# A change to a kernel

A Trainium2 kernel in raw Bass. Each change is traced through the code before it is run; then its result is given, and at the end why.

## The inputs

From the reference program:

~~~python
kernel_name = 'mk_prb_d1_jaxref_r8_77c25b'
~~~

The reference program's inputs, by name, type and shape:

~~~text
L0_attn_source: float32 [32, 256, 128]
L0_attn_Wq: float32 [16, 128, 64]
L0_attn_bq: float32 [16, 64]
L0_attn_Wk: float32 [16, 128, 64]
L0_attn_bk: float32 [16, 64]
L0_attn_Wv: float32 [16, 128, 64]
L0_attn_bv: float32 [16, 64]
L0_attn_Wc: float32 [1024, 128]
L0_attn_bc: float32 [128]
L0_ffn_gate_w: float32 [8, 128]
L0_ffn_gate_b: float32 [8]
L0_ffn_w1: float32 [8, 256, 128]
L0_ffn_b1: float32 [8, 256]
L0_ffn_w3: float32 [8, 256, 128]
L0_ffn_b3: float32 [8, 256]
L0_ffn_w2: float32 [8, 128, 128]
L0_ffn_b2: float32 [8, 128]
L0_ffn_sw1: float32 [256, 128]
L0_ffn_sb1: float32 [256]
L0_ffn_sw3: float32 [256, 128]
L0_ffn_sb3: float32 [256]
L0_ffn_sw2: float32 [128, 128]
L0_ffn_sb2: float32 [128]
~~~

## The kernel

This version passes the check below. Parts that the changes do not touch are left out, as marked.

~~~python
from contextlib import ExitStack
import numpy as np
import concourse.bass as bass
from concourse import mybir
ALU = mybir.AluOpType
ACT = mybir.ActivationFunctionType
AX = mybir.AxisListType
F32 = mybir.dt.float32
F32R = mybir.dt.float32r
I32 = mybir.dt.int32
U32 = mybir.dt.uint32
P = 128
H, DK = 16, 64
PAIRS = H // 2
DS = 4
E = 8
NE = E + 1
LIMIT = 7.0
ALPHA = 1.702
EPS = 1e-5
MASKED = -1e30
GROUP = 4
XS = 3
HALVES = 2
FIRST_R, END_R = 7, 31
D_PER_SEQ = DS - 1
class Duo:
    def __init__(self, k, end):
        self.b, self.d = divmod(k, DS)
        there = 0 <= k < DS * end
        self.shared = there and self.d == 0
        self.routed = there and self.d > 0 and FIRST_R <= self.b < END_R
        self.there = self.shared or self.routed
        if self.there:
            self.n = self.b + D_PER_SEQ * min(max(self.b - FIRST_R, 0), END_R - FIRST_R) + self.d
        if self.routed:
            self.r = D_PER_SEQ * (self.b - FIRST_R) + self.d - 1
def seq_added_at(k, end):
    if k == DS * (end - 1) + 2:
        return end - 2
    return k // DS - 2 if k % DS == 0 and 0 <= k // DS - 2 < end - 2 else None
def duo_added_at(k, end):
    u = Duo(k - 3 if k >= DS * (END_R - 1) + 4 else k - 4, end)
    return u if u.routed else None
def order_of_adds(end):
    of_tile, of_seq, n = {}, {}, 0
    for k in range(DS * end + 3):
        b = seq_added_at(k, end)
        if b is not None:
# ... lines 50 to 57 left out
def build(nc, source, Wq, bq, Wk, bk, Wv, bv, Wc, bc, gate_w, gate_b, w1, b1, w3, b3, w2, b2,
          sw1, sb1, sw3, sb3, sw2, sb2, out):
    B, L, D = source.shape
    assert D == P and L == 2 * P
    KT = L // P
    TILES = B * KT
    TOKENS = TILES * P
    GROUPS = TILES // GROUP
    HT = TILES // HALVES
    RT = 2 * HT + E
    RD = RT // 2
    assert RD * HALVES == D_PER_SEQ * (END_R - FIRST_R)
    SCALE = float(DK) ** -0.5
    QCOLS = [L - P * kt for kt in range(KT)]
    QOFF = [sum(QCOLS[:kt]) for kt in range(KT)]
    SW = sum(QCOLS)
    HALF_SEQS = B // HALVES
    LAST = DS * B
    STATS_FIRST = 3
    STATS_PARTS = [slice(0, 2 * GROUP * STATS_FIRST), slice(2 * GROUP * STATS_FIRST, TILES)]
    SMALL, CONSTS = 4, 9
    ROW = P - 1
    RT_CHOSEN, RT_COUNTED, RT_FIRST, RT_STEPS = 21, 37, 43, 52
# ... lines 81 to 84 left out
    xnT_dram = nc.dram_tensor("xnT_dram", (B, P, 2 * L), F32).ap()
    xn_dram = nc.dram_tensor("xn_dram", (TOKENS + P, P), F32).ap()
    sum_dram = nc.dram_tensor("sum_dram", (TOKENS + P, P), F32).ap()
    slots_dram = [nc.dram_tensor(f"slots_dram{h}", (P * RT, 2), I32).ap() for h in range(HALVES)]
    ctx = ExitStack()
    with ctx:
        def sb(name, shape, dt=F32):
            return ctx.enter_context(nc.sbuf_tensor(name, shape, dt))
        def ps(name):
            return ctx.enter_context(nc.psum_tensor(name, [P, 512], F32))
        def sem(name):
            return ctx.enter_context(nc.semaphore(name))
# ... lines 97 to 99 left out
        before = sb("before", [P, P], F32R)
# ... lines 101 to 103 left out
        w13 = [sb(f"w13{part}", [P, NE * 4 * P], F32R) for part in range(2)]
        w2T = sb("w2T", [P, NE * P])
        wc = sb("wc", [P, PAIRS, P])
        gateT = sb("gateT", [P, 2, E], F32R)
# ... lines 108 to 165 left out
        act_a = sb("act_a", [P, 2, 2, P])
        aT = sb("aT", [P, 2, 2, P])
        yu = sb("yu", [P, 3, 2, P])
        p_qk, p_v, p_sa, p_sb, p_sk, p_o, p_acc, p_h = [ps(n) for n in
            ("p_qk", "p_v", "p_sa", "p_sb", "p_sk", "p_o", "p_acc", "p_h")]
        p_s = [p_sa, p_sb]
        zeroed = sem("zeroed")
# ... lines 173 to 233 left out
        v_scaled = sem("v_scaled")
        av_done = sem("av_done")
        heads_ready = sem("heads_ready")
        wc_done = sem("wc_done")
        y_ready = sem("y_ready")
        added = sem("added")
        xu_in = [sem(f"xu_in{i}") for i in range(2)]
# ... lines 241 to 264 left out
        def at(table, k, first=0):
            return table.index(k) + first if k in table else None
        def group_at(k):
            return at(group_turns, k, 1)
        def gates_before(k):
            return 1 + sum(t + 1 < k for t in group_turns)
        def summed_at(k):
            late = group_at(k - 2) if k % DS == 1 else None
            now = group_at(k - 1) if k % DS else None
            return [g for g in (late, now) if g is not None]
        def w13_before(k):
            return 1 + sum(t < k for t in w13_turns)
        def w2_before(k):
            return 1 + sum(t < k for t in w2_turns)
        def duo(k):
            return Duo(k, B)
        def units_to(k):
            return 2 * sum(duo(x).there for x in range(k + 1))
        def scatters_at(h, k):
            if h == 0:
                return (4 if k in group_turns else 6 if k < 26 else 8) if 15 <= k <= 26 else 0
            return (3, 1, 2, 1)[k % DS] if k >= DS * FIRST_R + 1 else 0
        def w13_raw(e):
            return raw[:, 3 if e == E else 2 + e % 2, 0:4 * P].rearrange("p (w u d) -> p w u d", w=2, u=2)
        w2_raw = raw[:, 0, :].rearrange("p (e f) -> p e f", e=E)
        sw2_raw, gate_raw = raw_first[:, 0, :], raw_first[0:E, 1, :]
        def stats_at(k):
            return STATS_FIRST + k if 0 <= k < GROUPS // 2 - STATS_FIRST else None
        score_parts = [[(0, 0, 0), (1, 0, 0)], [(0, 1, 0), (1, 1, 0)], [(0, 0, 1), (0, 1, 1)], [(1, 0, 1), (1, 1, 1)]]
        def weight_of_tile(t):
            return slots[:, t, 1:2].bitcast(F32)
        def normalise(eng, g):
            eng.wait_ge(rstd_done, 2 if g < 2 * STATS_FIRST else 4)
            eng.wait_ge(xg_in[g % 2], 16 * (g // 2 + 1))
            eng.memset(xg[:, g % 2, :, ROW:P], 1.0)
            for t in range(GROUP):
                n = g * GROUP + t
                ins = eng.tensor_scalar(xg[:, g % 2, t, 0:ROW], xg[:, g % 2, t, 0:ROW], moments[:, n, 0:1], rstd[:, n:n + 1],
                                        ALU.add, ALU.mult)
            ins.then_inc(xn_done[g > 0], 1)
        qkv_banks = [(p_qk, p_v), (p_o, p_acc), (p_qk, p_v)]
        block = ctx.enter_context(nc.Block())
        @block.sync
        def _(sp):
            def load_x(g):
                sp.dma_start(xg[:, g % 2], x_rows[g * GROUP * P:(g + 1) * GROUP * P].rearrange("(t p) d -> p t d", p=P)).then_inc(xg_in[g % 2], 16)
# ... lines 311 to 319 left out
            def load_w13(e):
                for w, (routed, shared) in enumerate(((w1, sw1), (w3, sw3))):
                    src = routed[e] if e < E else shared
                    sp.dma_start(w13_raw(e)[:, w], src.rearrange("(u p) d -> p u d", p=P)).then_inc(raw_13_in[1 if e == E else e % 2], 16)
# ... lines 324 to 338 left out
            def store_xn(g):
                sp.wait_ge(xn_done[g > 0], max(g, 1))
                sp.dma_start(xn_dram[g * GROUP * P:(g + 1) * GROUP * P].rearrange("(t p) d -> p t d", p=P), xg[:, g % 2]).then_inc(xn_stored[g % 2], 16)
            def store_xnT(g):
                sp.wait_ge(xnT_lo, g + 1)
                for part in range(2):
                    n = GROUP // KT
                    dst = xnT_dram[g * n:(g + 1) * n].rearrange("s p (a l) -> p s a l", a=2)[:, :, part]
                    sp.dma_start(dst, xnT[part][:, g % 2].bitcast(F32).rearrange("p (s l) -> p s l", l=L)).then_inc(xnT_stored[g % 2], 16)
            def load_seq(b, par):
                sp.dma_start(xT[par][:, :, :].bitcast(F32).rearrange("p a l -> p (a l)"),
                             xnT_dram[b:b + 1].rearrange("s p n -> (s p) n")).then_inc(xT_in[par], 16)
            def copy_out(lo, hi):
                def rows(t):
                    return t[lo:hi].rearrange("(a r) d -> a (r d)", a=P)
                sp.dma_start(rows(out_rows), rows(sum_dram)).then_inc(out_stored, 16)
            def load_slots(h):
                sp.wait_ge(scattered[h], 16 * 2 * HT)
                sp.dma_start(slots[:, h * RT:(h + 1) * RT, :].rearrange("p j c -> p (j c)"),
                             slots_dram[h].rearrange("(p j) c -> p (j c)", p=P)).then_inc(slots_in[h], 16)
# ... lines 359 to 365 left out
            def init_sum(k):
                lo, hi = k * TOKENS // 4, (k + 1) * TOKENS // 4
                sp.dma_start(sum_dram[lo:hi].rearrange("(a r) d -> a (r d)", a=P), x_rows[lo:hi].rearrange("(a r) d -> a (r d)", a=P)).then_inc(sum_init, 16)
            def dstep(k):
                b, d = divmod(k, DS)
                g = group_at(k)
                if g is not None:
                    if g + 1 < GROUPS:
                        sp.wait_ge(xnT_done, g)
                        sp.wait_ge(xn_stored[(g - 1) % 2], 16 * ((g - 1) // 2 + 1))
                        load_x(g + 1)
                    store_xn(g)
                g = group_at(k - 1)
                if g is not None:
                    store_xnT(g)
                if k in range(3, 7):
                    init_sum(k - 3)
                e = at(w13_turns, k)
                if e is not None and e + 2 < E:
                    sp.wait_ge(wT_done, e + 2)
                    load_w13(e + 2)
                if k == DS * FIRST_R - 8:
                    sp.dma_start(b2_all[:, :], b2.rearrange("e (a d) -> a (e d)", a=1).to_broadcast([P, E * P])).then_inc(bias_in, 16)
                if k == DS * FIRST_R - 2:
                    load_slots(0)
                if k == DS * (FIRST_R + 10):
                    load_slots(1)
                if k == DS * (HALF_SEQS + 4):
                    need = max(adds_of_tile[RD - 1, 1], adds_of_seq[HALF_SEQS - 1]) + 1
                    sp.wait_ge(added, 16 * need)
                    copy_out(0, TOKENS // HALVES)
                if d == DS - 1 and b + 2 < B:
                    sp.wait_ge(v_proj, k + 1)
                    g = (b + 2) // (GROUP // KT)
                    sp.wait_ge(xnT_stored[g % 2], 32 * (g // 2 + 1))
                    load_seq(b + 2, b % 2)
            for k in range(LAST):
                dstep(k)
            sp.wait_ge(added, 16 * adds)
            sp.dma_start(last_sum[:, :, :], sum_dram[END_R * L:TOKENS].rearrange("(t p) d -> p t d", p=P)).then_inc(last_in, 16)
            copy_out(TOKENS // HALVES, END_R * L)
            sp.wait_ge(y_ready, B)
            sp.dma_start(out_rows[END_R * L:TOKENS].rearrange("(t p) d -> p t d", p=P), yout[(B - 1) % 2][:, :, :]).then_inc(out_stored, 16)
            sp.wait_ge(out_stored, 48)
        @block.gpsimd
        def _(pool):
# ... lines 412 to 428 left out
            pool.iota(tile_no[:, :], [[1, RT]], base=0, channel_multiplier=0,
                      allow_small_or_imprecise_dtypes=True).then_inc(consts, 1)
            empty = slots[:, 0:RT, :]
            pool.iota(empty[:, :, 0], [[0, RT]], base=TOKENS, channel_multiplier=1).then_inc(consts, 1)
# ... lines 433 to 463 left out
            def gather(u, i):
                t = 2 * u.r + i
                if t % RT == 0:
                    pool.wait_ge(slots_in[t // RT], 16)
                if u.r >= 2 and i == 0:
                    pool.wait_ge(xuT_done, u.r - 1)
                pool.indirect_dma_start(out=xu[:, u.r % 2, i, :], out_offset=None, in_=xn_dram[:, :],
                                        in_offset=bass.IndirectOffsetOnAxis(ap=slots[:, t, 0:1].bitcast(U32), axis=0)).then_inc(xu_in[u.r % 2], 16)
            def before_add(n):
                if n == 0:
                    pool.wait_ge(sum_init, 16 * 6)
                else:
                    pool.wait_ge(added, 16 * n)
            def add_tile(u, i):
                pool.wait_ge(yu_ready, 2 * u.r + i + 1)
                before_add(adds_of_tile[u.r, i])
                pool.indirect_dma_start(out=sum_dram[:, :], out_offset=bass.IndirectOffsetOnAxis(ap=slots[:, 2 * u.r + i, 0:1].bitcast(U32), axis=0),
                                        in_=yu[:, u.r % 3, i, :], in_offset=None, compute_op=ALU.add).then_inc(added, 16)
            def add_seq(b):
                pool.wait_ge(y_ready, b + 1)
                before_add(adds_of_seq[b])
                pool.dma_start(sum_dram[b * L:(b + 1) * L].rearrange("(t p) d -> p t d", p=P), yout[b % 2][:, :, :],
                               accum_op=ALU.add).then_inc(added, 16)
            def dstep(k):
                g = group_at(k)
                if g is not None:
                    normalise(pool, g)
                e = at(w13_turns, k + 1)
                if e:
                    fix_w13(e)
                if seq_added_at(k, B) is not None:
                    add_seq(seq_added_at(k, B))
                for i in range(2):
                    if duo(k + 2).routed:
                        gather(duo(k + 2), i)
                    if i == 1:
                        scatter_slots(1, k, 0, min(1, scatters_at(1, k)))
                    if duo_added_at(k, B):
                        add_tile(duo_added_at(k, B), i)
                scatter_slots(1, k, 1, scatters_at(1, k))
                scatter_slots(0, k, 0, scatters_at(0, k))
            for k in range(LAST + 3):
                dstep(k)
        @block.scalar
        def _(act):
            def load_stats(g):
                if g >= XS:
                    act.wait_ge(stats_done, g - XS + 1)
                act.dma_start(xs[:, g % XS], x_rows[g * 2 * GROUP * P:(g + 1) * 2 * GROUP * P].rearrange("(t p) d -> p t d", p=P)).then_inc(xs_in[g % XS], 16)
            def split_w13(e, bank):
                act.wait_ge(wT_done, 1 if e == E else e + 2)
                for w in range(2):
                    ins = act.activation(w13[0][:, (4 * e + 2 * w) * P:(4 * e + 2 * w + 2) * P].rearrange("p (two j) -> p two j", two=2),
                                         bank[:, 2 * P * w:2 * P * (w + 1)].rearrange("p (j two) -> p two j", two=2), ACT.Copy)
                ins.then_inc(wT_hi, 1)
            def halve_w2(e, n, bank, k):
                act.wait_ge(w2T_done, k)
                act.activation(w2T[:, e * P:(e + n) * P], bank[:, 0:n * P], ACT.Copy, scale=0.5).then_inc(w2T_ready, 1)
            def take_root(part):
                act.wait_ge(moments_done, part + 1)
                cols = STATS_PARTS[part]
                act.activation(rstd[:, cols], rstd[:, cols], ACT.Sqrt).then_inc(std_done, 1)
# ... lines 526 to 536 left out
            def split_xnT(g):
                bank = p_h if g else p_sk
                act.wait_ge(xnT_done, g + 1)
                if g >= 2:
                    act.wait_ge(xnT_stored[g % 2], 32 * (g // 2))
                act.activation(xnT[0][:, g % 2, :], bank[:, :], ACT.Copy).then_inc(xnT_hi, 1)
            def qk_evac(k, x):
                if k >= LAST:
                    return
                bank = (p_qk, p_v)[x]
# ... lines 547 to 551 left out
            def exps(k, part):
                if k >= LAST:
                    return
                if part == 0 and k >= 2:
                    act.wait_ge(av_done, k - 1)
                    act.wait_ge(rdenom_done, k - 1)
# ... lines 558 to 564 left out
            def heads_evac(k):
                if not 0 <= k < LAST:
                    return
                act.wait_ge(av_done, k + 1)
                if k >= 2:
                    act.wait_ge(wc_done, k - 1)
                act.activation(headsT[:, k % 2, :], p_o[:, :], ACT.Copy).then_inc(heads_ready, 1)
            def split_xu(u):
                act.wait_ge(xuT_done, u.r + 1)
                act.wait_ge(h_done, 2 * u.n)
                act.activation(xuT[0][:, :, :].rearrange("p i d -> p (i d)"), p_o[:, L:2 * L], ACT.Copy).then_inc(xuT_hi, 1)
            def copy_h3(u, i):
                act.wait_ge(h_done, 2 * u.n + i + 1)
                act.activation(h3[:, i, :], p_h[:, 2 * P:4 * P], ACT.Copy).then_inc(h3_ready, 1)
            def tanh(u):
                act.wait_ge(g_ready, u.n + 1)
                act.activation(th[:, :, :], gmin[:, :, :], ACT.Tanh, scale=ALPHA / 2).then_inc(tanh_done, 1)
            def evac_aT(u, other):
                act.wait_ge(aT_done, u.n + 1)
                if other.routed:
                    act.wait_ge(xuT_done, other.r + 1)
                if u.n >= 2:
                    act.wait_ge(out_done, u.n - 1)
                act.activation(aT[:, u.n % 2].rearrange("p i d -> p (i d)"), p_o[:, 0:L], ACT.Copy).then_inc(aT_ready, 1)
            def weigh(u):
                act.wait_ge(out_done, u.n + 1)
                for i in range(2):
                    if u.r >= 3:
                        act.wait_ge(added, 16 * (adds_of_tile[u.r - 3, i] + 1))
                    act.activation(yu[:, u.r % 3, i, :], p_qk[:, i * P:(i + 1) * P], ACT.Copy, scale=weight_of_tile(2 * u.r + i)).then_inc(y_weighed, 1)
            def dstep(k):
                u = duo(k)
                if duo(k - 3).routed:
                    weigh(duo(k - 3))
                if group_at(k - 1) is not None:
                    split_xnT(group_at(k - 1))
                if u.there:
                    copy_h3(u, 0)
                heads_evac(k - 2)
                qk_evac(k + 1, 0)
                qk_evac(k + 1, 1)
                exps(k, 0)
                if stats_at(k - 1) == GROUPS // 2 - 1:
                    take_root(1)
                exps(k, 1)
                if u.there:
                    copy_h3(u, 1)
                if duo(k - 1).there:
                    evac_aT(duo(k - 1), duo(k + 1))
                if duo(k + 1).routed:
                    split_xu(duo(k + 1))
                if at(w13_turns, k) is not None:
                    split_w13(at(w13_turns, k), p_o)
                if at(w2_turns, k) is not None:
                    halve_w2(4 * at(w2_turns, k), 4, p_o, at(w2_turns, k) + 2)
                exps(k, 2)
                exps(k, 3)
                if u.there:
                    tanh(u)
                g = stats_at(k - 1)
                if g is not None and g + XS < GROUPS // 2:
                    load_stats(g + XS)
                h = at(max_at, k)
                if h is not None:
                    act.wait_ge(gate_sub, h + 1)
                    act.activation(score[:, :, :], score[:, :, :], ACT.Exp).then_inc(gate_exp, 1)
# ... lines 631 to 636 left out
            qk_evac(0, 1)
            for k in range(LAST + 2):
                dstep(k)
        @block.tensor
        def _(pe):
            def three(dst, stat, mov, start, stop, **kw):
                pe.matmul(dst, stat[0], mov[0], start=start, stop=False, **kw)
                pe.matmul(dst, stat[1], mov[0], start=False, stop=False, **kw)
                return pe.matmul(dst, stat[0], mov[1], start=False, stop=stop, **kw)
            def turn_w13(e, bank):
                pe.wait_ge(raw_13_fixed, 1 if e == E else e + 2)
                for w in range(2):
                    for u in range(2):
                        ins = pe.transpose(bank[:, (2 * w + u) * P:(2 * w + u + 1) * P], w13_raw(e)[:, w, u, :], ident[:, :])
                ins.then_inc(wT_done, 1)
            def turn_w2(k):
                pe.wait_ge(raw_w2_in, 16)
                for e in range(4):
                    ins = pe.transpose(p_o[:, e * P:(e + 1) * P], w2_raw[:, 4 * k + e, :], ident[:, :])
                ins.then_inc(w2T_done, 1)
# ... lines 657 to 661 left out
            for i in range(3):
# ... lines 663 to 665 left out
                for k, bank in enumerate(qkv_banks[i]):
                    ins = pe.matmul(bank[:, :], pivot[:, :], raw[:, i, 512 * k:512 * (k + 1)], start=True, stop=True)
                ins.then_inc(qkv_turned, 1)
            turn_w13(E, p_sa)
# ... lines 670 to 672 left out
            pe.transpose(p_h[:, P:P + E], gate_raw, ident[0:E, 0:E]).then_inc(w2T_done, 1)
            def turn_xn(g, k):
                bank = p_h if g else p_sk
                pe.wait_ge(xn_done[g > 0], max(g, 1))
                if g:
                    pe.wait_ge(logits_ready, g)
                    pe.wait_ge(hgl_done, units_to(k))
                for h in range(HALVES):
                    if k > count_at[h]:
                        pe.wait_ge(rt, RT_STEPS * h + RT_COUNTED)
                for t in range(GROUP):
                    ins = pe.transpose(bank[:, t * P:(t + 1) * P], xg[:, g % 2, t, :], ident[:, :])
                ins.then_inc(xnT_done, 1)
            def gate(g, k):
                pe.wait_ge(xnT_lo, g + 1)
                pe.wait_ge(hgl_done, units_to(k))
                for t in range(GROUP):
                    cols = slice(t * P, (t + 1) * P)
                    dst = p_h[:, 2 * t * E:2 * (t + 1) * E]
                    pe.matmul(dst, xnT[0][:, g % 2, cols], gateT[:, :, :].rearrange("p a e -> p (a e)"),
                              start=True, stop=False, skip_group_check=True)
                    ins = pe.matmul(dst[:, 0:E], xnT[1][:, g % 2, cols], gateT[:, 0, :], start=False, stop=True, skip_group_check=True)
                ins.then_inc(gate_done, 1)
            def count_tokens(h, k):
                pe.wait_ge(hgl_done, units_to(k))
                pe.wait_ge(logits_ready, gates_before(k))
                pe.wait_ge(rt, RT_STEPS * h + RT_CHOSEN)
                m = chosen[:, :, :].rearrange("p t e -> p (t e)")
                pe.matmul(p_h[:, 0:HT * E], before[:, :], m, start=True, stop=True, skip_group_check=True)
                pe.matmul(p_h[:, HT * E:2 * HT * E], ones[:, :], m, start=True, stop=True, skip_group_check=True).then_inc(counted, 1)
            def project_qk(k, x):
                if k >= LAST:
                    return
                b, d = divmod(k, DS)
                par = b % 2
                bank = (p_qk, p_v)[x]
                if (d, x) == (0, 0):
                    if b < 2:
                        pe.wait_ge(first_xT, 4)
                    else:
                        pe.wait_ge(xT_in[par], 16 * (b // 2))
                if x == 0:
                    if k >= 1:
                        pe.wait_ge(qk_ready, 2 * k - 1)
                    u = duo(k - 4)
                    if u.routed:
                        pe.wait_ge(y_weighed, 2 * u.r + 2)
                elif k >= 2:
                    pe.wait_ge(v_scaled, k - 1)
                for j in range(2):
                    cols = slice((2 * d + x) * P, (2 * d + x + 1) * P)
                    ins = three(bank[:, j * L:(j + 1) * L], [w[:, j, cols] for w in wqkv],
                                [xT[par][:, part, :] for part in range(2)], start=True, stop=True)
                ins.then_inc(qk_proj, 1)
            def scores(k):
                if k >= LAST:
                    return
                def first_keys(x, hh):
                    rows = slice(DK * hh, DK * (hh + 1))
                    return pe.matmul(p_s[hh][:, x * L:(x + 1) * L], qk[rows, x, 1, 0:P], qk[rows, x, 0, :],
                                     start=True, stop=True, skip_group_check=True)
                def second_keys(x, hh):
                    rows = slice(DK * hh, DK * (hh + 1))
                    return pe.matmul(p_sk[:, (2 * hh + x) * P:(2 * hh + x + 1) * P], qk[rows, x, 1, P:L], qk[rows, x, 0, P:L],
                                     start=True, stop=True, skip_group_check=True)
                pe.wait_ge(qk_ready, 2 * k + 2)
                if k >= 1:
                    pe.wait_ge(masked, 4 * k)
                first_keys(0, 0)
                second_keys(0, 1)
                second_keys(1, 1).then_inc(scores_second, 1)
                first_keys(1, 0).then_inc(scores_first[0], 1)
                first_keys(0, 1)
                pe.wait_ge(scores_second, 2 * k + 1)
                second_keys(0, 0)
                first_keys(1, 1).then_inc(scores_first[1], 1)
                second_keys(1, 0).then_inc(scores_second, 1)
            def project_v(k):
                if k >= LAST:
                    return
                b, d = divmod(k, DS)
                if k + 1 < LAST:
                    pe.wait_ge(qk_ready, 2 * (k + 1) + 2)
                else:
                    pe.wait_ge(v_scaled, k)
                cols = slice(d * 2 * P, (d + 1) * 2 * P)
                for kt in range(KT):
                    dst = p_v[:, kt * 2 * P:(kt + 1) * 2 * P]
                    ins = three(dst, [xT[b % 2][:, part, kt * P:(kt + 1) * P] for part in range(2)],
                                [w[:, 2, cols] for w in wqkv], start=True, stop=True)
                ins.then_inc(v_proj, 1)
            def values(k):
                if not 0 <= k < LAST:
                    return
                pe.wait_ge(v_scaled, k + 1)
                if duo(k).there:
                    pe.wait_ge(aT_ready, duo(k).n + 1)
                if duo(k + 2).routed:
                    pe.wait_ge(xuT_lo, duo(k + 2).r + 1)
                if k + 1 in w13_turns:
                    pe.wait_ge(wT_lo, w13_before(k + 2))
                if k + 1 in w2_turns:
                    pe.wait_ge(w2T_ready, w2_before(k + 2))
                for x in range(2):
                    for kt in range(KT):
                        for hh in range(2):
                            rows = slice(DK * hh, DK * (hh + 1))
                            ins = pe.matmul(p_o[rows, x * L + kt * P:(x + 1) * L], vs[:, k % 2, kt, x * P + DK * hh:x * P + DK * (hh + 1)],
                                            probs[:, k % 2, x, hh, QOFF[kt]:QOFF[kt] + QCOLS[kt]],
                                            start=(kt == 0), stop=(kt == KT - 1), skip_group_check=True)
                ins.then_inc(av_done, 1)
            def out_projection(k):
                if not 0 <= k < LAST:
                    return
                b, d = divmod(k, DS)
                pe.wait_ge(heads_ready, k + 1)
                if d == 0 and b:
                    pe.wait_ge(y_ready, b)
                for x in range(2):
                    for tt in range(KT):
                        ins = pe.matmul(p_acc[:, tt * P:(tt + 1) * P], headsT[:, k % 2, x * L + tt * P:x * L + (tt + 1) * P], wc[:, 2 * d + x, :],
                                        start=(d == 0 and x == 0 and tt == 0), stop=False, skip_group_check=True)
                ins.then_inc(wc_done, 1)
            expert = {}
            def load_experts(u):
                if u.r % RD == 0:
                    pe.wait_ge(rt, RT_STEPS * (u.r // RD + 1))
                for i in range(2):
                    expert[u.r % 3, i] = pe.value_load(tile_expert[0:1, 2 * u.r + i:2 * u.r + i + 1], min_val=0, max_val=E - 1)
            def unit_in(u, i, k):
                if u.n or i:
                    pe.wait_ge(hgl_done, 2 * u.n + i)
                if i == 0 and k <= DS * FIRST_R:
                    pe.wait_ge(logits_ready, gates_before(k))
                    if group_at(k - 1) is not None:
                        pe.wait_ge(xnT_lo, group_at(k - 1) + 1)
                    for h in range(HALVES):
                        if k > count_at[h]:
                            pe.wait_ge(rt, RT_STEPS * h + RT_COUNTED)
                if u.shared:
                    stat = [xT[u.b % 2][:, part, i * P:(i + 1) * P] for part in range(2)]
                    w = [w[:, E * 4 * P:] for w in w13]
                else:
                    pe.wait_ge(xuT_lo, u.r + 1)
                    stat = [xuT[part][:, i, :] for part in range(2)]
                    where = bass.ds(expert[u.r % 3, i] * (4 * P), 4 * P)
                    w = [w[:, where] for w in w13]
                three(p_h[:, :], stat, w, start=True, stop=True).then_inc(h_done, 1)
            def unit_turn(u):
                pe.wait_ge(a_ready, u.n + 1)
                for i in range(2):
                    ins = pe.transpose(p_o[:, i * P:(i + 1) * P], act_a[:, u.n % 2, i, :], ident[:, :])
                ins.then_inc(aT_done, 1)
            def turn_xu(u):
                pe.wait_ge(xu_in[u.r % 2], 32 * (u.r // 2 + 1))
                for i in range(2):
                    ins = pe.transpose(p_o[:, L + i * P:L + (i + 1) * P], xu[:, u.r % 2, i, :], ident[:, :])
                ins.then_inc(xuT_done, 1)
            def unit_out(u, k):
                pe.wait_ge(aT_ready, u.n + 1)
                if u.shared:
                    for i in range(2):
                        ins = pe.matmul(p_acc[:, i * P:(i + 1) * P], aT[:, u.n % 2, i, :], w2T[:, E * P:], start=False, stop=False,
                                        skip_group_check=True)
                    ins.then_inc(out_done, 1)
                    return
                if k + 1 < LAST:
                    pe.wait_ge(qk_ready, 2 * (k + 1) + 1)
                where = [bass.ds(expert[u.r % 3, i] * P, P) for i in range(2)]
                for i in range(2):
                    ins = pe.matmul(p_qk[:, i * P:(i + 1) * P], aT[:, u.n % 2, i, :], w2T[:, where[i]], start=True, stop=True, skip_group_check=True)
                ins.then_inc(out_done, 1)
            def dstep(k):
                u = duo(k)
                if u.routed:
                    load_experts(u)
                scores(k)
                values(k - 2)
                for h in range(HALVES):
                    if k == count_at[h]:
                        count_tokens(h, k)
                if u.there:
                    unit_in(u, 0, k)
                project_qk(k + 1, 0)
                project_qk(k + 1, 1)
                if u.there:
                    unit_in(u, 1, k)
                if group_at(k - 1) is not None and k % DS:
                    gate(group_at(k - 1), k)
                if k in w13_turns:
                    pe.wait_ge(heads_ready, k - 1)
                    turn_w13(at(w13_turns, k), p_o)
                if k in w2_turns:
                    pe.wait_ge(heads_ready, k - 1)
                    turn_w2(at(w2_turns, k))
                out_projection(k - 2)
                if duo(k - 1).there or duo(k + 1).routed:
                    pe.wait_ge(heads_ready, k - 1)
                if duo(k - 1).there:
                    unit_turn(duo(k - 1))
                if duo(k + 1).routed:
                    turn_xu(duo(k + 1))
                project_v(k)
                if duo(k - 2).there:
                    unit_out(duo(k - 2), k)
                if group_at(k - 1) is not None and k % DS == 0:
                    gate(group_at(k - 1), k)
                if group_at(k) is not None:
                    turn_xn(group_at(k), k)
            turn_xn(0, 0)
            pe.wait_ge(weights_ready, 2)
            pe.wait_ge(qkv_bias_in, 32)
            project_qk(0, 0)
            project_qk(0, 1)
            pe.wait_ge(weights_ready, 3)
            gate(0, -1)
            pe.wait_ge(small_in, 16 * SMALL)
            for k in range(LAST + 2):
                dstep(k)
        @block.vector
        def _(dve):
            dve.memset(zeros[:, :], 0.0).then_inc(zeroed_dve, 1)
            dve.memset(ones[:, :].bitcast(F32), 1.0)
            for e in range(E):
                dve.memset(first_key[:, e:e + 1], float(E - e))
            dve.memset(restart[:, :, 1:], 1.0)
            dve.memset(restart[:, :, 0:1], 0.0).then_inc(weights_ready, 1)
            dve.wait_ge(qkv_bias_raw_in, 16 * 3)
            dve.tensor_copy(qkv_bias[1][:, :], qkv_bias[0][:, :]).then_inc(qkv_bias_hi, 1)
            dve.wait_ge(qkv_bias_hi, 1)
            dve.tensor_tensor(qkv_bias[2][:, :], qkv_bias[0][:, :], qkv_bias[1][:, :].bitcast(F32), ALU.subtract).then_inc(qkv_bias_lo, 1)
            dve.wait_ge(bias13_turned, 1)
            dve.tensor_copy(b13T[:, :, :, :], p_sb[:, 0:4 * NE].rearrange("p (u w e) -> p w u e", u=2, w=2)).then_inc(b13T_ready, 1)
            dve.wait_ge(consts, 5)
            dve.tensor_copy(before[:, :], before_f[:, :])
            def statistics(g):
                dve.wait_ge(xs_in[g % XS], 16 * (g // XS + 1))
                for t in range(2 * GROUP):
                    ins = dve.bn_stats(stats[:, g % XS, t, :], xs[:, g % XS, t, :])
                ins.then_inc(stats_done, 1)
                dve.wait_ge(stats_done, g + 1)
                for t in range(2 * GROUP):
                    ins = dve.bn_aggr(moments[:, 2 * GROUP * g + t, :], stats[:, g % XS, t, :])
                return ins
            def add_eps(part):
                dve.wait_ge(rstd_done, 2 * part + 1)
                cols = STATS_PARTS[part]
                dve.tensor_scalar(moments[:, cols, 0], moments[:, cols, 0], -1.0, None, ALU.mult)
                dve.tensor_scalar(rstd[:, cols], moments[:, cols, 1], EPS, None, ALU.add).then_inc(moments_done, 1)
            def invert_std(part):
                dve.wait_ge(std_done, part + 1)
                cols = STATS_PARTS[part]
                dve.reciprocal(rstd[:, cols], rstd[:, cols]).then_inc(rstd_done, 1)
                dve.wait_ge(rstd_done, 2 * part + 2)
            def split_w13(e, bank):
                dve.wait_ge(wT_hi, 1 if e == E else e + 2)
                for w in range(2):
                    def halves(t):
                        return t[:, (4 * e + 2 * w) * P:(4 * e + 2 * w + 2) * P].rearrange("p (two j) -> p two j", two=2)
                    ins = dve.tensor_tensor(halves(w13[1]), bank[:, 2 * P * w:2 * P * (w + 1)].rearrange("p (j two) -> p two j", two=2),
                                            halves(w13[0]).bitcast(F32), ALU.subtract)
                ins.then_inc(wT_lo, 1)
            for g in range(STATS_FIRST):
                ins = statistics(g)
            ins.then_inc(rstd_done, 1)
            add_eps(0)
            invert_std(0)
            normalise(dve, 0)
            for i in range(3):
                dve.wait_ge(qkv_hi, i + 1)
                for k, bank in enumerate(qkv_banks[i]):
                    cols = slice(512 * k, 512 * (k + 1))
                    ins = dve.tensor_tensor(wqkv[1][0:ROW, i, cols], bank[0:ROW, :], wqkv[0][0:ROW, i, cols].bitcast(F32), ALU.subtract)
                ins.then_inc(weights_ready if i == 2 else qkv_lo, 1)
            def split_xnT(g):
                dve.wait_ge(xnT_hi, g + 1)
                if g >= 2:
                    dve.wait_ge(xnT_stored[g % 2], 32 * (g // 2))
                dve.tensor_tensor(xnT[1][:, g % 2, :], (p_h if g else p_sk)[:, :], xnT[0][:, g % 2, :].bitcast(F32), ALU.subtract).then_inc(xnT_lo, 1)
            steps_done = [0]
            def then(ins):
                steps_done[0] += 1
                ins.then_inc(rt, 1)
                dve.wait_ge(rt, steps_done[0])
            def over_experts(t):
                return t[:, :].unsqueeze(2).to_broadcast([P, HT, E])
            def subtract_max(h):
                lg = logits[:, h * HT:(h + 1) * HT, :]
                dve.wait_ge(logits_ready, GROUPS // HALVES * (h + 1))
                then(dve.tensor_reduce(red[0][:, :], lg, AX.X, ALU.max))
                dve.tensor_tensor(score[:, :, :], lg, over_experts(red[0]), ALU.subtract).then_inc(gate_sub, 1)
            def gate_softmax(h):
                dve.wait_ge(consts, CONSTS)
                dve.wait_ge(gate_exp, h + 1)
                then(dve.tensor_reduce(red[0][:, :], score[:, :, :], AX.X, ALU.add))
                then(dve.reciprocal(red[1][:, :], red[0][:, :]))
                then(dve.tensor_tensor(score[:, :, :], score[:, :, :], over_experts(red[1]), ALU.mult))
                then(dve.tensor_tensor(ranked[:, :, :], score[:, :, :], gate_bb[:, :].unsqueeze(1).to_broadcast([P, HT, E]), ALU.add))
            def choose(h, c):
                keys = first_key[:, :].unsqueeze(1).to_broadcast([P, HT, E])
                then(dve.tensor_reduce(red[0][:, :], ranked[:, :, :], AX.X, ALU.max))
                then(dve.tensor_tensor(scratch[:, :, :], ranked[:, :, :], over_experts(red[0]), ALU.is_equal))
                then(dve.tensor_tensor(scratch[:, :, :], scratch[:, :, :], keys, ALU.mult))
                then(dve.tensor_reduce(red[0][:, :], scratch[:, :, :], AX.X, ALU.max))
                then(dve.tensor_tensor(hit[c][:, :, :], keys, over_experts(red[0]), ALU.is_equal))
                if c == 0:
                    then(dve.scalar_tensor_tensor(out=ranked[:, :, :], in0=hit[0][:, :, :], scalar=MASKED, in1=ranked[:, :, :],
                                                  op0=ALU.mult, op1=ALU.add))
            def weigh_choice(h, c):
                then(dve.tensor_tensor(scratch[:, :, :], hit[c][:, :, :], score[:, :, :], ALU.mult))
                then(dve.tensor_reduce(weight[c][:, :], scratch[:, :, :], AX.X, ALU.add))
                then(dve.tensor_copy(pairs[:, h, c, :, 1].bitcast(F32), weight[c][:, :]))
                then(dve.tensor_copy(pairs[:, h, c, :, 0], token_no[:, h * HT:(h + 1) * HT]))
            def sum_choices(h):
                then(dve.tensor_tensor(chosen[:, :, :], hit[0][:, :, :], hit[1][:, :, :], ALU.add))
                assert steps_done[0] == RT_STEPS * h + RT_CHOSEN, steps_done[0]
# ... lines 989 to 1000 left out
            def place_tokens(h):
                then(dve.tensor_tensor(upto[:, :, :], upto[:, :, :], count[:, :, :], ALU.subtract))
                then(dve.tensor_tensor(upto[:, :, :], upto[:, :, :], per_e[3][:, :].unsqueeze(2).to_broadcast([P, E, HT]), ALU.add))
                then(dve.tensor_tensor(ranked[:, :, :], p_h[:, 0:HT * E].rearrange("p (t e) -> p t e", e=E),
                                       upto[:, :, :].rearrange("p e t -> p t e"), ALU.add))
                assert steps_done[0] == RT_STEPS * h + RT_COUNTED, steps_done[0]
            def place_choice(h, c):
                then(dve.tensor_tensor(scratch[:, :, :], hit[c][:, :, :], ranked[:, :, :], ALU.mult))
                then(dve.tensor_reduce(slot_f[0][:, :], scratch[:, :, :], AX.X, ALU.add))
                then(dve.tensor_copy(slot_i[0][:, :], slot_f[0][:, :]))
                then(dve.tensor_single_scalar(slot_i[1][:, :], slot_i[0][:, :], P - 1, ALU.bitwise_and))
                then(dve.tensor_single_scalar(slot_i[2][:, :], slot_i[0][:, :], 7, ALU.arith_shift_right))
                then(dve.scalar_tensor_tensor(out=slot_row[:, h, c, :], in0=slot_i[1][:, :], scalar=float(RT), in1=slot_i[2][:, :],
                                              op0=ALU.mult, op1=ALU.add))
            def number_tiles(h):
                then(dve.tensor_tensor(end_cmp[:, :, :], tile_no[:, :].unsqueeze(2).to_broadcast([P, RT, E]),
                                       per_e[2][:, :].unsqueeze(1).to_broadcast([P, RT, E]), ALU.is_ge))
                then(dve.tensor_reduce(tile_e[:, :], end_cmp[:, :, :], AX.X, ALU.add))
                then(dve.tensor_scalar(tile_expert[:, h * RT:(h + 1) * RT], tile_e[:, :], float(E - 1), None, ALU.min))
                assert steps_done[0] == RT_STEPS * (h + 1), steps_done[0]
            def sum_logits(g):
                dve.wait_ge(gate_done, g + 1)
                lg = logits[:, g * GROUP:(g + 1) * GROUP, :]
                halves = p_h[:, 0:2 * GROUP * E].rearrange("p (t a e) -> p t e a", a=2, e=E)
                dve.tensor_reduce(lg, halves, AX.X, ALU.add).then_inc(logits_ready, 1)
            def mask_and_max(k, part):
                if k >= LAST:
                    return
                if k >= 1:
                    dve.wait_ge(probs_ready, 4 * (k - 1) + part + 1)
                if part < 2:
                    dve.wait_ge(scores_first[part], k + 1)
                else:
                    dve.wait_ge(scores_second, 2 * k + 2)
                for x, hh, kt in score_parts[part]:
                    cols = slice(QOFF[kt], QOFF[kt] + QCOLS[kt])
                    scores = p_sk[:, (2 * hh + x) * P:(2 * hh + x + 1) * P] if kt else p_s[hh][:, x * L:(x + 1) * L]
                    ins = dve.tensor_tensor_reduce(out=masked_s[:, x, hh, cols], in0=scores,
                                                   in1=mask[:, 0:QCOLS[kt]], scale=-SCALE, scalar=-MASKED,
                                                   op0=ALU.add, op1=ALU.min, accum_out=neg_max[:, x, hh, kt:kt + 1])
                ins.then_inc(masked, 1)
            def invert_denom(k):
                if k >= LAST:
                    return
                dve.wait_ge(probs_ready, 4 * k + 4)
                dve.reciprocal(rdenom[:, k % 2], denom[:, k % 2]).then_inc(rdenom_done, 1)
            def scale_values(k):
                if k >= LAST:
                    return
                dve.wait_ge(rdenom_done, k + 1)
                dve.wait_ge(v_proj, k + 1)
                if k >= 2:
                    dve.wait_ge(av_done, k - 1)
                dve.tensor_tensor(vs[:, k % 2].rearrange("p t (h k) -> p t h k", h=4),
                                  p_v[:, :].rearrange("p (t h k) -> p t h k", t=KT, h=4),
                                  rdenom[:, k % 2].unsqueeze(3).to_broadcast([P, KT, 4, DK]), ALU.mult).then_inc(v_scaled, 1)
            def split_xu(u):
                dve.wait_ge(xuT_hi, u.r + 1)
                dve.tensor_tensor(xuT[1][:, :, :].rearrange("p i d -> p (i d)"), p_o[:, L:2 * L],
                                  xuT[0][:, :, :].rearrange("p i d -> p (i d)").bitcast(F32), ALU.subtract).then_inc(xuT_lo, 1)
            def unit_product(u, i):
                dve.wait_ge(h3_ready, 2 * u.n + i + 1)
                dve.tensor_tensor(hgl[:, i, :], p_h[:, 0:2 * P], h3[:, i, :], ALU.mult).then_inc(hgl_done, 1)
            def unit_clip(u):
                dve.wait_ge(hgl_done, 2 * u.n + 2)
                dve.tensor_scalar(gmin[:, :, :], hgl[:, :, 0:P], LIMIT, None, ALU.min).then_inc(g_ready, 1)
            def unit_clip_linear(u):
                dve.tensor_scalar(lclip[:, :, :], hgl[:, :, P:2 * P], LIMIT, -LIMIT, ALU.min, ALU.max).then_inc(l_ready, 1)
            def unit_gate(u):
                dve.wait_ge(tanh_done, u.n + 1)
                dve.scalar_tensor_tensor(out=tg[:, :, :], in0=th[:, :, :], scalar=1.0, in1=gmin[:, :, :],
                                         op0=ALU.add, op1=ALU.mult).then_inc(tg_done, 1)
            def unit_linear(u):
                dve.wait_ge(tg_done, u.n + 1)
                if u.n >= 2:
                    dve.wait_ge(aT_done, u.n - 1)
                dve.scalar_tensor_tensor(out=act_a[:, u.n % 2], in0=lclip[:, :, :], scalar=1.0, in1=tg[:, :, :],
                                         op0=ALU.add, op1=ALU.mult).then_inc(a_ready, 1)
            def add_bias(u):
                if u.r == 0:
                    dve.wait_ge(bias_in, 16)
                for i in range(2):
                    t = 2 * u.r + i
                    e = dve.value_load(tile_expert[0:1, t:t + 1], min_val=0, max_val=E - 1)
                    dve.wait_ge(y_weighed, t + 1)
                    dve.scalar_tensor_tensor(out=yu[:, u.r % 3, i, :], in0=b2_all[:, bass.ds(e * P, P)], scalar=weight_of_tile(t),
                                             in1=yu[:, u.r % 3, i, :], op0=ALU.mult, op1=ALU.add).then_inc(yu_ready, 1)
            def finish(b):
                dve.wait_ge(wc_done, DS * (b + 1))
                if b >= 2:
                    dve.wait_ge(added, 16 * (adds_of_seq[b - 2] + 1))
                base = out_bias[:, 2, :].unsqueeze(1).to_broadcast([P, KT, P])
                if b == B - 1:
                    dve.wait_ge(last_based, 1)
                    base = last_sum[:, :, :]
                dve.tensor_tensor(yout[b % 2][:, :, :], p_acc[:, 0:L].rearrange("p (t d) -> p t d", t=KT), base, ALU.add).then_inc(y_ready, 1)
            def base_of_last():
                dve.wait_ge(last_in, 16)
                dve.tensor_tensor(last_sum[:, :, :], last_sum[:, :, :], out_bias[:, 2, :].unsqueeze(1).to_broadcast([P, KT, P]),
                                  ALU.add).then_inc(last_based, 1)
            def dstep(k):
                u = duo(k)
                mask_and_max(k, 0)
                if u.there:
                    unit_product(u, 0)
                mask_and_max(k, 1)
                if group_at(k - 1) is not None:
                    split_xnT(group_at(k - 1))
                mask_and_max(k, 2)
                mask_and_max(k, 3)
                if u.there:
                    unit_product(u, 1)
                if duo(k + 1).routed:
                    split_xu(duo(k + 1))
                if u.there:
                    unit_clip(u)
                    unit_clip_linear(u)
                for g in summed_at(k):
                    sum_logits(g)
                if at(w13_turns, k) is not None:
                    split_w13(at(w13_turns, k), p_o)
                g = stats_at(k)
                if g is not None:
                    ins = statistics(g)
                    if g == GROUPS // 2 - 1:
                        ins.then_inc(rstd_done, 1)
                        add_eps(1)
                if stats_at(k - 1) == GROUPS // 2 - 1:
                    invert_std(1)
                for h in range(HALVES):
                    if k == max_at[h]:
                        subtract_max(h)
                    if k == softmax_at[h]:
                        gate_softmax(h)
                    if k == first_at[h]:
                        choose(h, 0)
                    if k == second_at[h]:
                        choose(h, 1)
                        sum_choices(h)
                    if k == place_at[h]:
                        place_tiles(h)
                    if k == place_second_at[h]:
                        place_choice(h, 1)
                if duo(k - 3).routed:
                    add_bias(duo(k - 3))
                invert_denom(k)
                scale_values(k)
                for h in range(HALVES):
                    if k == first_at[h]:
                        weigh_choice(h, 0)
                    if k == second_at[h]:
                        weigh_choice(h, 1)
                    if k == place_at[h]:
                        place_tokens(h)
                    if k == place_first_at[h]:
                        place_choice(h, 0)
                        assert steps_done[0] == RT_STEPS * h + RT_FIRST, steps_done[0]
                    if k == place_second_at[h]:
                        number_tiles(h)
                if k == LAST + 1:
                    base_of_last()
                if k > DS and k % DS == 1:
                    finish(k // DS - 1)
                if u.there:
                    unit_gate(u)
                    unit_linear(u)
            split_xnT(0)
            dve.wait_ge(xnT_lo, 1)
            for par in range(2):
                dve.tensor_copy(xT[par][:, 1, :], xnT[1][:, 0, par * L:(par + 1) * L].bitcast(F32)).then_inc(first_xT, 1)
            split_w13(E, p_sa)
            dve.wait_ge(gate_hi, 1)
            dve.tensor_tensor(gateT[:, 1, :], p_h[:, P:P + E], gateT[:, 0, :].bitcast(F32), ALU.subtract).then_inc(weights_ready, 1)
            dve.wait_ge(small_in, 16 * SMALL)
            dve.tensor_tensor(out_bias[:, 2, :], out_bias[:, 0, :], out_bias[:, 1, :], ALU.add)
            sum_logits(0)
            for k in range(LAST + 2):
                dstep(k)
_INS = ["source", "Wq", "bq", "Wk", "bk", "Wv", "bv", "Wc", "bc"], ["gate_w", "gate_b", "w1", "b1", "w3", "b3", "w2", "b2",
        "sw1", "sb1", "sw3", "sb3", "sw2", "sb2"]
def kernel(**inputs):
    import numpy as np
    import concourse.bacc as bacc
    from concourse.bass_utils import run_bass_kernel_spmd
    nc = bacc.Bacc("TRN2", target_bir_lowering=False, num_devices=1)
    names = [f"L0_attn_{n}" for n in _INS[0]] + [f"L0_ffn_{n}" for n in _INS[1]]
    arrays = {f"in_{n}": np.ascontiguousarray(inputs[n]) for n in names}
    args = [nc.dram_tensor(n, a.shape, F32, kind="ExternalInput").ap() for n, a in arrays.items()]
    out = nc.dram_tensor("out_0", arrays["in_L0_attn_source"].shape, F32, kind="ExternalOutput").ap()
    build(nc, *args, out)
    return run_bass_kernel_spmd(nc, [arrays], core_ids=[0]).results[0]["out_0"]
~~~

## The check

Each version is built for the chip and then run in the instruction-level simulator with its race detector on. The run must end, and the outputs must be finite and agree with the reference within bounds. A version can fail by a data race, a semaphore race, a deadlock, NaN or inf, wrong values, a read of memory that it has not written, or a refusal by the build. The simulator fills memory that was never written with NaN and refuses most reads of bytes that still belong to an earlier tile.

## Change 1, to the kernel above

~~~diff
--- before.py
+++ after.py
@@ -786,12 +786,10 @@
                     return
                 b, d = divmod(k, DS)
                 pe.wait_ge(heads_ready, k + 1)
-                if d == 0 and b:
-                    pe.wait_ge(y_ready, b)
                 for x in range(2):
                     for tt in range(KT):
                         ins = pe.matmul(p_acc[:, tt * P:(tt + 1) * P], headsT[:, k % 2, x * L + tt * P:x * L + (tt + 1) * P], wc[:, 2 * d + x, :],
-                                        start=(d == 0 and x == 0 and tt == 0), stop=False, skip_group_check=True)
+                                        start=False, stop=False, skip_group_check=True)
                 ins.then_inc(wc_done, 1)
             expert = {}
             def load_experts(u):
@@ -831,8 +829,10 @@
             def unit_out(u, k):
                 pe.wait_ge(aT_ready, u.n + 1)
                 if u.shared:
+                    if u.b:
+                        pe.wait_ge(y_ready, u.b)
                     for i in range(2):
-                        ins = pe.matmul(p_acc[:, i * P:(i + 1) * P], aT[:, u.n % 2, i, :], w2T[:, E * P:], start=False, stop=False,
+                        ins = pe.matmul(p_acc[:, i * P:(i + 1) * P], aT[:, u.n % 2, i, :], w2T[:, E * P:], start=(i == 0), stop=False,
                                         skip_group_check=True)
                     ins.then_inc(out_done, 1)
                     return
@@ -848,6 +848,7 @@
                     load_experts(u)
                 scores(k)
                 values(k - 2)
+                out_projection(k - 3)
                 for h in range(HALVES):
                     if k == count_at[h]:
                         count_tokens(h, k)
@@ -865,7 +866,6 @@
                 if k in w2_turns:
                     pe.wait_ge(heads_ready, k - 1)
                     turn_w2(at(w2_turns, k))
-                out_projection(k - 2)
                 if duo(k - 1).there or duo(k + 1).routed:
                     pe.wait_ge(heads_ready, k - 1)
                 if duo(k - 1).there:
@@ -887,7 +887,7 @@
             pe.wait_ge(weights_ready, 3)
             gate(0, -1)
             pe.wait_ge(small_in, 16 * SMALL)
-            for k in range(LAST + 2):
+            for k in range(LAST + 3):
                 dstep(k)
         @block.vector
         def _(dve):
@@ -1115,6 +1115,8 @@
                 if u.there:
                     unit_clip(u)
                     unit_clip_linear(u)
+                if k > DS and k % DS == 2:
+                    finish(k // DS - 1)
                 for g in summed_at(k):
                     sum_logits(g)
                 if at(w13_turns, k) is not None:
@@ -1159,8 +1161,6 @@
                         number_tiles(h)
                 if k == LAST + 1:
                     base_of_last()
-                if k > DS and k % DS == 1:
-                    finish(k // DS - 1)
                 if u.there:
                     unit_gate(u)
                     unit_linear(u)
@@ -1174,7 +1174,7 @@
             dve.wait_ge(small_in, 16 * SMALL)
             dve.tensor_tensor(out_bias[:, 2, :], out_bias[:, 0, :], out_bias[:, 1, :], ALU.add)
             sum_logits(0)
-            for k in range(LAST + 2):
+            for k in range(LAST + 3):
                 dstep(k)
 _INS = ["source", "Wq", "bq", "Wk", "bk", "Wv", "bv", "Wc", "bc"], ["gate_w", "gate_b", "w1", "b1", "w3", "b3", "w2", "b2",
         "sw1", "sb1", "sw3", "sb3", "sw2", "sb2"]
~~~

### Trace

1. Hunks in order.
 - `out_projection`: loses `pe.wait_ge(y_ready, b)`; every matmul to `p_acc` becomes `start=False`.
 - `unit_out`, shared branch: gains `pe.wait_ge(y_ready, u.b)` for `u.b` above 0, and `start=(i == 0)` on `p_acc`.
 - PE `dstep`: `out_projection(k - 3)` right after `values(k - 2)`; `out_projection(k - 2)` after the weight turns is gone (`headsT`, `heads_ready`, `wc_done`).
 - PE loop: 131 trips instead of 130.
 - DVE `dstep`: `finish` moves from k % 4 == 1, late, to k % 4 == 2, after `unit_clip_linear` (`p_acc`, `yout`, `y_ready`, `wc_done`).
 - DVE loop: 131 trips.

2. Sizes. `RD * HALVES == 3 * 24` gives RD = 36 and RT = 72; `RT = 2 * HT + E` gives HT = 32, so TILES = 64, B = 32 and LAST = 128. `Duo(124)` is shared with b = 31; 125 to 127 are not there, since routing stops at b = 31.

3. Does the accumulation group still start correctly? Sequence b: `unit_out(duo(4b))` runs in dstep 4b+2, and `out_projection(4b..4b+3)` in dsteps 4b+3 to 4b+6. So the shared unit is now the first writer of `p_acc`. Its i = 0 matmul clears the written-bits of the whole bank; the i = 1 matmul, `start=False`, finds clear bits on columns 128 to 255 and overwrites. The Trainium skill's PSUM page states that a first matmul clears the full 2 KiB bank over the quadrants written, and that later ones overwrite where the bit is clear. The projections then add on both halves. The order inside dstep 4b+2 also holds: `out_projection(4b-1)` precedes `unit_out(duo(4b))`, so sequence b-1 is complete first.

4. Is sequence b-1 read before the bank restarts? `finish(b-1)` runs in DVE dstep 4b+2 with `wc_done >= 4b`, which `out_projection(4b-1)` supplies. `unit_out` waits `y_ready >= b`, the increment of that `finish`. For b = 1: finish(0) in dstep 6 needs `wc_done` 4 from PE dstep 6, then `y_ready` 1 frees `unit_out(duo(4))`. Closed by the moved wait.

5. Can that wait deadlock? Before `finish` in DVE dstep k = 4b+2 stand the masks, `unit_product(u, 0/1)`, `split_xnT(group_at(k - 1))` where there is such a group, `split_xu(duo(k + 1))` and the two clips of `u`. They need `scores(k)`, `unit_in(u, 0/1)`, `turn_xu(duo(k+1))` and, for `split_xnT`, the `turn_xn` of PE dstep k - 1, all ahead of `unit_out` in PE dstep k. ACT reaches `split_xu` through `evac_aT(duo(k-1))`, fed by `unit_turn(duo(k-1))`, also ahead. `evac_aT` needs `out_done >= u.n - 1`, meaning units up to duo(k-3), done in dstep k-1. No cycle among the printed lines.

6. Consumers of `y_ready`. `add_seq(b)` runs in Pool dstep 4b+8, after DVE dstep 4b+6. The tail case, `add_seq(30)` in Pool dstep 126, waits `y_ready` 31 from `finish(30)` in DVE dstep 126; that finish waits for the add of sequence 28, issued in Pool dstep 120. It can proceed. `finish(31)` falls in DVE dstep 130, after `base_of_last()` in dstep 129, and the longer loops reach it. PE dstep 130 runs `out_projection(127)`, giving `wc_done` 128.

7. `headsT` slots: `heads_evac(x)` waits `wc_done >= x - 1`, that is `out_projection(x-2)`, in PE dstep x+1. ACT reaches that evacuation in its dstep x+2, so no cycle. The RAW side keeps `heads_ready >= k' + 1`.

8. What else did the removed `out_projection(k - 2)` protect? Its `heads_ready >= k-1` in dstep k stood before the next dstep's `values(k - 1)`, which overwrites `p_o` from `start=(kt == 0)`. In the new order `values(k - 2)` precedes `out_projection(k - 3)`, whose wait `heads_ready >= k - 2` comes after the overwrite. Does anything else make `values(k-2)` follow `heads_evac(k-3)`, which reads all of `p_o`?

9. Middle trips. The conditional `pe.wait_ge(heads_ready, k - 1)` in the previous dstep covers k when duo(k-2) is there or duo(k) is routed. For k = 7 neither holds (duo(5) absent, duo(7) not routed). There `scores(7)` waits `qk_ready >= 16`, tied to `qk_evac(7, ...)`, which ACT calls in dstep 6 after `heads_evac(4)`. ScalarE is strict FIFO, so this appears to order the read before `values(5)`. The increment inside `qk_evac` is in left-out lines, so the middle trips are not counted as faults.

10. Last trips. In dstep 128 `scores(128)` returns at `if k >= LAST`, so no `qk_ready` wait is made. `values(126)` waits only `v_scaled >= 127`: duo(126) and duo(128) are not there. Weight turns must precede the first routed unit at k = 29, so those waits do not apply. The previous PE dstep, 127, runs `scores(127)` (`qk_ready` 256, tied to ACT dstep 126, which holds `heads_evac(124)`), `values(125)`, `out_projection(124)` (`heads_ready` 125), and `project_v(127)` (`v_scaled` 127). Its conditional `heads_ready` wait is skipped: duo(126) and duo(128) are absent.

11. `heads_evac(125)` is in ACT dstep 127 and waits `av_done` 126 from `values(125)`; its increment makes `heads_ready` 126. Does `v_scaled` 127 imply it? That comes from `scale_values(126)`, which needs `rdenom_done` 127, `v_proj` 127 and `av_done` 125. `invert_denom(126)` needs `probs_ready` 508, tied to `exps(126, 3)` in ACT dstep 126. None reaches ACT dstep 127. So TensorE's write of `p_o` by `values(126)` is unordered with ScalarE's read by `heads_evac(125)`. In the old code dstep 127 ran `out_projection(125)` with `heads_ready >= 126`, before that write.

12. The same gap repeats: dstep 128's later `out_projection(125)` waits only 126, so `values(127)` in dstep 129 is not held behind `heads_evac(126)`, which would need 127. The PSUM page says engines touching one bank and quadrant at once collide. `project_v(127)` may put enough time between them for the numbers to survive, but time is not an order.

13. Weighing. The group restart, the `y_ready` hand-off and the tail trips hold. The unprotected rewrite of `p_o` at `values(126)` and `values(127)` is missing an order on every schedule, so a race report on `p_o` is the forecast; a changed output would be only a consequence of it.

Verdict before the run: it fails with a data race (chance of passing: 8 in 100).

### Result

The version failed with a data race.

~~~text
PsumBankConflict: PSUM bank conflict (core 0): PE WRITE(p_o) and the earlier Activation READ(p_o) both use PSUM bank 5, partitions 0-31, and nothing orders them: the earlier instruction is Activation instruction #2088 and engine PE is only synchronized with Activation instructions through #2087.
Prior Instruction I-7080 : ACT Activation wait:S[wc_done]>=124 out=[dt.float32@headsT_set+512:[[1024, 128], [1, 512]]] in=[dt.float32@p_o_set:[[512, 128], [1, 512]], 0, 1, 0] func=ActivationFunctionType.Copy  update:S[heads_ready]++1
Current Instruction I-18968 :  PE Matmult wait:S[v_scaled]>=127 out=[dt.float32@p_o_set:[[512, 64], [1, 256]]] in=[dt.float32@probs_set:[[3072, 128], [1, 256]], dt.float32@vs_set:[[1024, 128], [1, 64]]] start_tensor_calc=True stop_tensor_calc=False tile_size=(128, 64) tile_position=(0, 0) 
~~~

## Trying a fix

Steps 10 to 12 found this fault. `wc_done>=124` marks `heads_evac(125)`, Activation #2088; `v_scaled>=127` marks `values(126)`, which knows ScalarE only through #2087. `values` needs its own `heads_ready` wait, also covering `values(127)` and the middle trips of step 9.

~~~diff
--- before.py
+++ after.py
@@ -766,4 +766,6 @@
                     return
                 pe.wait_ge(v_scaled, k + 1)
+                if k >= 1:
+                    pe.wait_ge(heads_ready, k)
                 if duo(k).there:
                     pe.wait_ge(aT_ready, duo(k).n + 1)
~~~

`heads_evac(k - 1)` raises `heads_ready` to k, so each `values(k)` now follows the preceding read of `p_o`. That evacuation needs `values(k - 1)` and `out_projection(k - 3)`, both earlier on TensorE, so the wait adds no cycle among the printed lines. The moved projections and `finish` keep their places. A second fault hidden behind the first, perhaps in left-out lines or the longer tail, is the remaining risk; a pass is likely. Chance of passing: 90 in 100.

The patched version passed the check.

The run confirms that the added `heads_ready` wait passes the check with the moved projections, the restart in the shared unit and the later `finish` all kept; the patched version was not run on a chip. The patch cures the missing order at its source. It gives up only the freedom to begin `values(k)` before `heads_evac(k - 1)` has read `p_o`, which was never safe. On trips already ordered the added wait only repeats an order.

## Why change 1 failed

The rule that decides the case comes from the checker's message: two engines on one PSUM bank and quadrant need an order. The Trainium skill's PSUM page states the same hazard: a TensorE write beside a ScalarE read there at the same time raises `PSUM_COLLISION`, and the read mostly returns wrong data. On a chip the run could end with that error and wrong data if they overlap; this was not tried. Before the change, the wait inside `out_projection(k - 2)` protected the next dstep's `values(k - 1)`.

The trace in hindsight. Steps 8, 10 and 11 decided it, and they hold: the moved wait, the conditional skipped at the tail, and `v_scaled` 127 reaching only ACT dstep 126.

Step 9 rested on the left-out increment in `qk_evac`; the report came first at `values(126)`, so no earlier trip was flagged in that run. Step 10's placing of the weight turns and step 12's remark on `project_v(127)` as a time gap were inferences.

The second instance, `values(127)` against `heads_evac(126)`, is not named in the printed message. By the printed lines it was real, since dstep 128's `out_projection(125)` waits for 126 while 127 is needed. In the patched version `values(127)` waits for `heads_ready` 127.

To carry over. When a consumer with a semaphore wait is moved behind the next writer of a PSUM bank or any other buffer, check whether that wait also ordered the write after another engine's read, and trace the last trips, where the waits after an `if k >= LAST` return and the waits of absent units disappear.
